# Modulated causal attention with rotary embedding, followed by a gated expert layer

A Trainium2 kernel in raw Bass, and a series of changes to it. Each change is traced through the code, then its result is given.

The kernel normalises and modulates the input, runs sixteen heads of causal attention, and finishes with an output projection and an expert layer. The heads form a software pipeline: in each 40-step slot the tensor engine scores and weighs head h, computes the score chunks behind the row maxima of head h+1 and projects head h+2. The scalar engine's `exponentiate` writes `prob` and `prob_hi` from `psS`, and the vector engine and GPSIMD share the subtractions that fill `prob_lo`. The tensor engine's `weigh` multiplies both halves with `v16` into `psV`. Counting semaphores order all of this: `Head.count` turns a head and a step into a cumulative count, offset by `CREDIT`.

## The inputs

The reference program's inputs, by name, type and shape:

~~~text
L0_attn_x: float32 [1, 2048, 128]
L0_attn_w_qkv: float32 [128, 16, 192]
L0_attn_b_qkv: float32 [16, 192]
L0_attn_w_out: float32 [16, 64, 128]
L0_attn_b_out: float32 [128]
L0_ffn_Wg: float32 [128, 8]
L0_ffn_bg: float32 [8]
L0_ffn_W1: float32 [8, 128, 512]
L0_ffn_b1: float32 [8, 512]
L0_ffn_W2: float32 [8, 512, 128]
L0_ffn_b2: float32 [8, 128]
L0_c: float32 [1, 128]
L0_wmod: float32 [128, 768]
~~~

## The kernel

This version passes the check below. Parts that the changes do not touch are left out, as marked.

~~~python
import math
from contextlib import ExitStack
import concourse.bass as bass
from concourse import mybir
F32 = mybir.dt.float32
F32R = mybir.dt.float32r
BF16 = mybir.dt.bfloat16
F16 = mybir.dt.float16
ALU = mybir.AluOpType
ACT = mybir.ActivationFunctionType
AX = mybir.AxisListType
P = 128
T = 2048
D = 128
H = 16
DH = 64
NT = T // P
TB = 512
NB = T // TB
TPB = TB // P
E = 8
HID = 512
HC = HID // P
EPS = 1e-5
QKW = 256
NEXT = 4
KA = DH + NEXT
KM = KA + 1
VW = DH + 1
NP = 6
LOW_LEAD = 1
LEAD = 3
SHIFT = math.log(32.0)
CREDIT = 64
STEPS = []
for _b in range(NB):
    for _kt in range(TPB * (_b + 1)):
        _d = max(0, _kt - TPB * _b)
        STEPS.append((_b, _kt, TB * _b + P * _d, TB - P * _d))
NS = len(STEPS)
BLOCK_END = [max(n for n, s in enumerate(STEPS) if s[0] == b) + 1 for b in range(NB)]
CHUNKS = []
for _qt in range(NT):
    for _k0 in range(0, P * (_qt + 1), TB):
        _n = min(TB, P * (_qt + 1) - _k0)
        CHUNKS.append((_qt, _k0, _n, _k0 + _n == P * (_qt + 1)))
NC = len(CHUNKS)
PROJ_AT = [1, 5, 8, 11]
TO_ROPE, TO_SUM, TO_HIGH, TO_LOW = 1, 2, 4, 5
SPLIT_AT = 20
MAX_FROM, MAX_TO = 9, 31
FINAL_AT = MAX_TO
LOW_BY = [int(j % 2 == 1 if j < 12 else j < MAX_TO) for j in range(NS)]
LOW_DONE = [LOW_BY[:_j + 1].count(LOW_BY[_j]) for _j in range(NS)]
LOW_ALL = [LOW_BY.count(0), LOW_BY.count(1)]
CHUNKS_AT = [[] for _ in range(NS)]
for _c in range(NC):
    CHUNKS_AT[MAX_FROM + _c * (MAX_TO - MAX_FROM) // NC].append(_c)
class Head:
    def __init__(self, pair, par):
        self.pair, self.par = pair, par
    def plus(self, n):
        k = self.par + n
        return Head(self.pair + k // 2, k % 2)
    def count(self, per, k):
        return self.pair * (2 * per) + (self.par * per + k + CREDIT)
    def turns(self, per):
        return self.pair * per + (per + CREDIT)
def wait(engine, semaphore, value):
    if not isinstance(value, int) or value > CREDIT:
        engine.wait_ge(semaphore, value)
def build(nc, x, c_col, wmod, cossin, ext, consts, wqk, bqk, wv, bv, wout, bout,
          wg, bg, w1, b1, w2, b2, out):
    ctx = ExitStack()
    with ctx:
        def sb(name, shape, dt):
            return ctx.enter_context(nc.sbuf_tensor(name, shape, dt))
        def ps(name):
            return ctx.enter_context(nc.psum_tensor(name, [P, 2, TB], F32))
        def sem(name):
            return ctx.enter_context(nc.semaphore(name))
        v_dram = nc.dram_tensor("v_scratch", [H, P, NT, 2, DH], F16).ap()
        att_dram = nc.dram_tensor("att_scratch", [T, H * DH], F32).ap()
        ext_dram = nc.dram_tensor("alibi_scratch", [H, 2, NEXT, T], F32R).ap()
        wt_dram = nc.dram_tensor("router_scratch", [E, T], F32).ap()
        psS, psM, psV, psJ = ps("psS"), ps("psM"), ps("psV"), ps("psJ")
        xt = sb("xt", [P, NT, D], F32)
        hTh = sb("hTh", [P, T], F32R)
        hTl = sb("hTl", [P, T], F32R)
        Kx = sb("Kx", [P, 2, T], F32R)
        Qx = sb("Qx", [P, 2, T], F32R)
        Kl = sb("Kl", [P, 2, T], F32R)
        Ql = sb("Ql", [P, 2, T], F32R)
        qk_parts = [sb("qk_parts_0", [P, 2, T], F32R), sb("qk_parts_1", [P, 2, T], F32R)]
        qk = sb("qk", [P, T], F32)
        rope_sin = sb("rope_sin", [P, 2, TB], F32)
        prob = sb("prob", [P, NP, TB], F32)
        cs = sb("cs", [P, 2, T], F32)
        wf = sb("wf", [P, 2, QKW], F32)
        wh = sb("wh", [P, 2, QKW], F32R)
        wl = sb("wl", [P, 2, QKW], F32R)
        bqk_sb = sb("bqk_sb", [P, 2, H], F32)
        v16 = sb("v16", [P, 2, NT, 2 * VW], F16)
        prob_hi = sb("prob_hi", [P, NP, TB], F16)
        prob_lo = sb("prob_lo", [P, NP, TB], F16)
        vscale = sb("vscale", [P, 4], F32)
        att = sb("att", [P, 2, NT, DH], F32)
        eye = sb("eye", [P, P], F32)
        eye16 = sb("eye16", [P, P], BF16)
        maskq = sb("maskq", [P, P], BF16)
        maskk = sb("maskk", [P, P], BF16)
        ones = sb("ones", [P, P], F32)
        mxp = sb("mxp", [P, NT, NB], F32)
        mx = sb("mx", [P, NT], F32)
        negm = sb("negm", [NT, P], F32R)
        rden = sb("rden", [P, TPB], F32)
        ccol = sb("ccol", [P, 4], F32)
        modc = sb("modc", [P, 8], F32)
        ga = sb("ga", [P, D], F32)
        stats = sb("stats", [P, NT, 6], F32)
        mv = sb("mv", [P, NT, 2], F32)
        rstd = sb("rstd", [P, NT], F32)
        brow = sb("brow", [1, 2, D], F32)
        bvc = sb("bvc", [P, 8], F32)
        wg_sb = sb("wg_sb", [P, E], F32)
        bg_sb = sb("bg_sb", [E, 2], F32)
        b1_sb = sb("b1_sb", [P, E * HC], F32)
        b2_sb = sb("b2_sb", [E, D], F32)
        wo_hi = sb("wo_hi", [P, 8 * D], F32R)
        wo_lo = sb("wo_lo", [P, 8 * D], F32R)
        qk_hi, qk_lo = qk_parts[0][:, 0, :], qk_parts[0][:, 1, :]
        stage = qk_parts[1][:].rearrange("p a b -> p (a b)").bitcast(F32)
        gtmp = prob[:, 4, 0:2 * D].rearrange("p (a b) -> p a b", b=D)
        x2 = prob[:, 5, 0:2 * D].rearrange("p (a b) -> p a b", b=D)
        xn2 = prob[:, 5, 2 * D:4 * D].rearrange("p (a b) -> p a b", b=D)
        masks = prob[:, 5, 0:2 * P].rearrange("p (a b) -> p a b", b=P)
        wo_f = stage[:, 0:8 * D]
        w_mod = prob[:, 0:2, :].rearrange("p a b -> p (a b)")[:, 0:6 * D]
        wv_f = att[:, 0, :, :].rearrange("p a b -> p (a b)")
        wv_abs = att[:, 1, :, :].rearrange("p a b -> p (a b)")
        k1h, k1l = (a[:].rearrange("p a b -> p (a b)") for a in (Kx, Qx))
        k2h, k2l = (a[:].rearrange("p a b -> p (a b)") for a in (Kl, Ql))
        w1_f = cs[:].rearrange("p a b -> p (a b)")
        w2_f = stage
        router = qk[0:E, :]
        h2 = prob[:, 0:NB, :].rearrange("p a b -> p (a b)")
        spread = [stage, cs[:].rearrange("p a b -> p (a b)")]
        acc, ctmp = rope_sin[:, 0, :], rope_sin[:, 1, :]
        gacc = att[:, 0, :, :].rearrange("p a b -> p (a b)")[:, 0:TB]
        s_ld = sem("setup_loaded")
        s_ld_tab = sem("tables_loaded")
# ... lines 152 to 220 left out
        ALL = {name: count * H + CREDIT for name, count in
               (("sc", NS), ("exp", NS), ("lo", NB), ("hi", NB), ("rope", 2 * NB), ("att", NB), ("neg", 1), ("pv", NS))}
        def slots(engine, slot):
            slot(Head(-1, 0), False, False, True)
            slot(Head(-1, 1), False, True, True)
            with engine.Fori(0, H // 2 - 1) as pair:
                slot(Head(pair, 0), True, True, True)
                slot(Head(pair, 1), True, True, True)
            slot(Head(H // 2 - 1, 0), True, True, False)
            slot(Head(H // 2 - 1, 1), True, False, False)
        def tiles(engine, step):
            step(Head(0, 0), True, False, False)
            step(Head(0, 1), True, True, False)
            with engine.Fori(1, NT // 2) as pair:
                step(Head(pair, 0), True, True, True)
                step(Head(pair, 1), True, True, True)
            step(Head(NT // 2, 0), False, True, True)
            step(Head(NT // 2, 1), False, False, True)
        def index(h):
            return h.pair * 2 + h.par
        def weights_low(engine, h, j):
            w = STEPS[j][3]
            wait(engine, s_exp, h.count(NS, j + 1))
            wait(engine, s_pv, h.count(NS, j + 1 - NP))
            engine.tensor_tensor(prob_lo[:, j % NP, 0:w], prob[:, j % NP, 0:w], prob_hi[:, j % NP, 0:w],
                                 ALU.subtract).then_inc(s_pl[LOW_BY[j]], 1)
        def hidden(buf, i):
            return buf[:, (i % 4) * TB:(i % 4 + 1) * TB]
        setup_loads = [
            (xt[:], x.rearrange("(n p) d -> p n d", p=P)), (ccol[:, 0:1], c_col), (w_mod, wmod),
            (eye[:], consts[:, 0, :]), (masks, consts[:, 1:3, :]), (wv_f, wv), (wo_f, wout), (bvc[:], bv), (brow[:, 0, :], bout),
            (bqk_sb[:], bqk), (wg_sb[:], wg), (bg_sb[:, 0:1], bg), (b1_sb[:], b1), (b2_sb[:], b2)]
        table_loads = [(stage[:, T:2 * T], ext.rearrange("h s r t -> (h s r) t")), (cs[:], cossin)]
        @block.vector
        def _(dve):
            n = [0]
            def link(ins, name=None):
                n[0] += 1
                ins.then_inc(s_v0, 1)
                dve.wait_ge(s_v0, n[0])
                if name:
                    mark[name] = n[0]
            link(dve.memset(ones[:], 1.0))
            link(dve.memset(mxp[:], -3.0e38))
            link(dve.memset(v16[:], 1.0))
            for par in range(2):
                link(dve.memset(Kx[64:96, par, :].bitcast(F32), 1.0), "ones")
            dve.wait_ge(s_ld, 16 * len(setup_loads))
            link(dve.tensor_copy(eye16[:], eye[:]))
            link(dve.tensor_copy(maskq[:], masks[:, 0, :]))
            link(dve.tensor_copy(maskk[:], masks[:, 1, :]))
            dve.wait_ge(s_a0, 1)
            link(dve.tensor_scalar(ccol[:, 2:3], ccol[:, 1:2], 1.0, None, ALU.add))
            link(dve.reciprocal(ccol[:, 3:4], ccol[:, 2:3]))
            link(dve.tensor_tensor(ccol[:, 1:2], ccol[:, 0:1], ccol[:, 3:4], ALU.mult))
            link(dve.tensor_scalar(gtmp[:, 0, :], ones[:], ccol[:, 1:2], None, ALU.mult), "silu")
            for t in range(NT):
                dve.bn_stats(stats[:, t, :], xt[:, t, :]).then_inc(s_v0, 1)
# ... lines 279 to 322 left out
            link(dve.tensor_reduce(vscale[:, 0:1], psM[:].rearrange("p a b -> p (a b)"), AX.X, ALU.max))
            link(dve.tensor_scalar(vscale[:, 1:2], vscale[:, 0:1], 1e-30, 2.0 ** -15, ALU.max, ALU.mult))
            link(dve.reciprocal(vscale[:, 2:3], vscale[:, 1:2]), "scale")
            dve.wait_ge(s_p0, 7)
            link(dve.tensor_tensor(brow[:, 1, :], psJ[0:1, 0, 0:D], brow[:, 0, :], ALU.add), "brow")
            link(dve.tensor_scalar(wo_f, wo_f, vscale[:, 1:2], None, ALU.mult), "wout")
            dve.wait_ge(s_a0, 7)
# ... lines 330 to 332 left out
            for t in range(NT):
                k = t % 2
                dve.wait_ge(s_vcopy_a, t + 1)
                if t >= 2:
                    dve.wait_ge(s_vst[k], 32 * (t // 2))
                dve.scalar_tensor_tensor(prob_lo[:, 2 * k:2 * k + 2, :], (psV if k else psM)[:],
                                         vscale[:, 2:3], prob_hi[:, 2 * k:2 * k + 2, :], ALU.mult,
                                         ALU.subtract).then_inc(s_vcopy_v, 1)
            dve.wait_ge(s_ld_tab, 16 * len(table_loads))
            def rope(g, b):
                t = slice(b * TB, (b + 1) * TB)
                wait(dve, s_proj, g.count(NB, b + 1))
                wait(dve, s_lo, g.count(NB, b + 1 - NB))
                dve.scalar_tensor_tensor(qk[:, t], psJ[:, 0, :], bqk_sb[:, 0, bass.ds(index(g), 1)],
                                         cs[:, 0, t], ALU.add, ALU.mult).then_inc(s_rope, 1)
                wait(dve, s_qk, g.count(NB, b - 1))
                dve.scalar_tensor_tensor(rope_sin[:, b % 2, :], psJ[:, 1, :],
                                         bqk_sb[:, 1, bass.ds(index(g), 1)], cs[:, 1, t],
                                         ALU.add, ALU.mult).then_inc(s_rope, 1)
            def reduce_chunk(g, c):
                qt, k0, w, _ = CHUNKS[c]
                wait(dve, s_mm, g.count(NC, c + 1))
                if c == 0:
                    wait(dve, s_m, g.count(1, 0))
                dve.tensor_reduce(mxp[:, qt, k0 // TB:k0 // TB + 1], psM[:, c % 2, 0:w], AX.X,
                                  ALU.max).then_inc(s_red, 1)
            def maxima(g):
                wait(dve, s_red, g.count(NC, NC))
                dve.tensor_reduce(mx[:], mxp[:], AX.X, ALU.max).then_inc(s_m, 1)
                wait(dve, s_mt, g.count(1, 1))
                wait(dve, s_mrow[g.plus(-1).par], g.plus(-1).turns(16))
                dve.tensor_scalar(negm[:], psM[0:NT, 0, 0:P], -1.0, SHIFT, ALU.mult,
                                  ALU.add).then_inc(s_neg, 1)
            def normalise(h, b):
                wait(dve, s_pv, h.count(NS, BLOCK_END[b]))
                wait(dve, s_att, h.count(NB, b))
                vals = psV[:, b % 2, 0:TPB * VW].rearrange("p (t w) -> p t w", w=VW)
                dve.reciprocal(rden[:], vals[:, :, DH]).then_inc(s_rden, 1)
                wait(dve, s_rden, h.count(NB, b + 1))
                if b == 0:
                    wait(dve, s_att_st[h.par], h.plus(-2).turns(16))
                dve.tensor_tensor(att[:, h.par, b * TPB:(b + 1) * TPB, :], vals[:, :, 0:DH],
                                  rden[:].unsqueeze(2).to_broadcast([P, TPB, DH]),
                                  ALU.mult).then_inc(s_att, 1)
            def slot(h, attend, maximum, project):
                for j in range(NS):
                    if attend and j + LOW_LEAD < NS and LOW_BY[j + LOW_LEAD] == 0:
                        weights_low(dve, h, j + LOW_LEAD)
                    if attend and j - 1 in BLOCK_END:
                        normalise(h, BLOCK_END.index(j - 1))
                    if project and j - TO_ROPE in PROJ_AT:
                        rope(h.plus(2), PROJ_AT.index(j - TO_ROPE))
                    if maximum:
                        for c in CHUNKS_AT[j]:
                            reduce_chunk(h.plus(1), c)
                        if j == FINAL_AT:
                            maxima(h.plus(1))
                if maximum and LOW_LEAD:
                    weights_low(dve, h.plus(1), 0)
                if attend:
                    normalise(h, NB - 1)
            slots(dve, slot)
            def low_tile(t):
                k = t.par
                wait(dve, s_ah, t.count(1, 1))
                wait(dve, s_y, t.count(1, -1))
                dve.tensor_tensor(qk_lo[:, k * 1024:(k + 1) * 1024],
                                  (psM if k else psS)[:].rearrange("p a b -> p (a b)"),
                                  qk_hi[:, k * 1024:(k + 1) * 1024], ALU.subtract).then_inc(s_al, 1)
            def norm_tile(t):
                k = t.par
                step = [0]
                def then(ins, needed=True):
                    step[0] += 1
                    ins.then_inc(s_x2, 1)
                    if needed:
                        wait(dve, s_x2, t.count(8, step[0]))
                wait(dve, s_y, t.count(1, 1))
                xcur = xt[:, bass.ds(index(t), 1), :].rearrange("p a b -> p (a b)")
                then(dve.tensor_tensor(gtmp[:, k, :], psV[:, k, 0:D], ga[:], ALU.mult))
                then(dve.tensor_tensor(x2[:, k, :], gtmp[:, k, :], xcur, ALU.add))
                then(dve.bn_stats(stats[:, k, :], x2[:, k, :]))
                then(dve.tensor_scalar(xcur, x2[:, k, :], 1.0, None, ALU.mult), False)
                then(dve.bn_aggr(mv[:, k, :], stats[:, k, :]))
                then(dve.tensor_scalar(rstd[:, k:k + 1], mv[:, k, 1:2], EPS, None, ALU.add))
                wait(dve, s_sq, t.count(1, 1))
                then(dve.reciprocal(rstd[:, k:k + 1], rstd[:, k:k + 1]))
                wait(dve, s_xT, t.count(1, -1))
                dve.tensor_scalar(xn2[:, k, :], x2[:, k, :], mv[:, k, 0:1], rstd[:, k:k + 1],
                                  ALU.subtract, ALU.mult).then_inc(s_x2, 1)
            def modulate_tile(t):
                wait(dve, s_xT, t.count(1, 1))
                dve.tensor_scalar(h2[:, bass.ds(index(t) * P, P)], psJ[:, t.par, 0:P], modc[:, 4:5],
                                  modc[:, 3:4], ALU.mult, ALU.add).then_inc(s_h2, 1)
            def tile_step(t, turn, project, modulate):
                if turn:
                    low_tile(t)
                if project:
                    norm_tile(t.plus(-1))
                if modulate:
                    modulate_tile(t.plus(-2))
# ... lines 434 to 443 left out
            def hidden_low(tb, i):
                wait(dve, s_hf, tb.count(E * HC, i + 1))
                wait(dve, s_hh, tb.count(E * HC, i + 1))
                wait(dve, s_dn, tb.count(E * HC, i - 3))
                dve.tensor_tensor(hidden(qk_lo, i), prob[:, i % 4, :], hidden(qk_hi, i),
                                  ALU.subtract).then_inc(s_hl, 1)
            def combine(tb, e):
                wait(dve, s_dn, tb.count(E * HC, HC * (e + 1)))
                wait(dve, s_c, tb.count(2 * E + 2, 2 * e + 1))
                dve.tensor_tensor(ctmp, psV[:, (e + 1) % 2, :], spread[tb.par][:, e * TB:(e + 1) * TB],
                                  ALU.mult).then_inc(s_c, 1)
                wait(dve, s_c, tb.count(2 * E + 2, 2 * e + 2))
                dve.tensor_tensor(acc, acc, ctmp, ALU.add).then_inc(s_c, 1)
            with dve.Fori(0, NB // 2) as pair:
                for k in range(2):
# ... lines 459 to 473 left out
                    xb = xt[:, bass.ds(index(tb) * TPB, TPB), :].rearrange("p a b -> p (a b)")
                    dve.tensor_tensor(xb, psJ[:, k, :], xb, ALU.add).then_inc(s_out, 1)
        @block.scalar
        def _(act):
            act.wait_ge(s_ld, 16 * len(setup_loads))
            act.activation(ccol[:, 1:2], ccol[:, 0:1], ACT.Exp, scale=-1.0).then_inc(s_a0, 1)
            act.wait_ge(s_ld_tab, 16 * len(table_loads))
            act.copy(Kl[:, 0, :], stage[:, T:2 * T]).then_inc(s_alibi, 1)
# ... lines 482 to 489 left out
            for t in range(NT):
                act.wait_ge(s_vproj, t + 1)
                k = t % 2
                if t >= 2:
                    act.wait_ge(s_vst[k], 32 * (t // 2))
                act.activation(prob_hi[:, 2 * k:2 * k + 2, :], (psV if k else psM)[:], ACT.Copy,
                               scale=vscale[:, 2:3]).then_inc(s_vcopy_a, 1)
            for par in range(2):
                act.wait_ge(s_vst[par], 32 * NT // 2)
            def weights_high(g):
                wait(act, s_w[g.par], g.turns(16))
                wait(act, s_proj, g.count(NB, -NB))
                act.copy(wh[:, g.par, :], wf[:, g.par, :]).then_inc(s_wh, 1)
            def high(g, b):
                t = slice(b * TB, (b + 1) * TB)
                wait(act, s_qk, g.count(NB, b + 1))
                if b == 0:
                    wait(act, s_kx[g.par], g.plus(-2).turns(64))
                    wait(act, s_kq[g.par], g.plus(-2).turns(64))
                act.copy(qk_parts[g.par][:, 0, t], qk[:, t]).then_inc(s_hi, 1)
            def exponentiate(h, j):
                w = STEPS[j][3]
                wait(act, s_sc, h.count(NS, j + 1))
                wait(act, s_pv, h.count(NS, j + 1 - NP))
                act.activation(prob[:, j % NP, 0:w], psS[:, j % 2, 0:w], ACT.Exp)
                act.activation(prob_hi[:, j % NP, 0:w], psS[:, j % 2, 0:w], ACT.Exp).then_inc(s_exp, 1)
            def slot(h, attend, maximum, project):
                for j in range(NS):
                    if attend:
                        exponentiate(h, j)
                    if project and j == SPLIT_AT:
                        weights_high(h.plus(3))
                    if project and j - TO_HIGH in PROJ_AT:
                        high(h.plus(2), PROJ_AT.index(j - TO_HIGH))
            weights_high(Head(0, 0))
            slots(act, slot)
            act.wait_ge(s_sc, ALL["sc"])
            act.wait_ge(s_ld_w1, 16)
            act.copy(k1h, w1_f).then_inc(s_fwh, 1)
            act.wait_ge(s_ld_w2, 16)
            act.copy(k2h, w2_f).then_inc(s_fwh, 1)
            def tile_step(t, turn, project, modulate):
                if turn:
                    k = t.par
                    wait(act, s_atT, t.count(1, 1))
                    wait(act, s_y, t.count(1, -1))
                    act.copy(qk_hi[:, k * 1024:(k + 1) * 1024],
                             (psM if k else psS)[:].rearrange("p a b -> p (a b)")).then_inc(s_ah, 1)
                if project:
                    n = t.plus(-1)
                    wait(act, s_x2, n.count(8, 6))
                    act.activation(rstd[:, n.par:n.par + 1], rstd[:, n.par:n.par + 1],
                                   ACT.Sqrt).then_inc(s_sq, 1)
# ... lines 543 to 562 left out
        def _(pool):
            pool.wait_ge(s_vproj, NT)
            def projection_weights_low(g):
                wait(pool, s_wh, g.count(1, 1))
                wait(pool, s_w[g.par], g.turns(16))
                wait(pool, s_proj, g.count(NB, -NB))
                pool.tensor_tensor(wl[:, g.par, :], wf[:, g.par, :], wh[:, g.par, :],
                                   ALU.subtract).then_inc(s_wl, 1)
            def sum_block(g, b):
                t = slice(b * TB, (b + 1) * TB)
                wait(pool, s_rope, g.count(2 * NB, 2 * b + 2))
                pool.tensor_tensor(qk[:, t], qk[:, t], rope_sin[:, b % 2, :], ALU.add).then_inc(s_qk, 1)
            def low_block(g, b):
                t = slice(b * TB, (b + 1) * TB)
                wait(pool, s_hi, g.count(NB, b + 1))
                if b == 0:
                    wait(pool, s_kx[g.par], g.plus(-2).turns(64))
                    wait(pool, s_kq[g.par], g.plus(-2).turns(64))
                pool.tensor_tensor(qk_parts[g.par][:, 1, t], qk[:, t], qk_parts[g.par][:, 0, t], ALU.subtract).then_inc(s_lo, 1)
            def slot(h, attend, maximum, project):
                for j in range(NS):
                    if attend and LOW_BY[j]:
                        weights_low(pool, h, j)
                    if project and j == SPLIT_AT:
                        projection_weights_low(h.plus(3))
                    if project and j - TO_SUM in PROJ_AT:
                        sum_block(h.plus(2), PROJ_AT.index(j - TO_SUM))
                    if project and j - TO_LOW in PROJ_AT:
                        low_block(h.plus(2), PROJ_AT.index(j - TO_LOW))
# ... lines 592 to 604 left out
        def _(pe):
# ... lines 606 to 612 left out
            for b in range(NB):
                if b >= 2:
                    pe.wait_ge(s_v0, mark["hT", b - 2])
                for t in range(TPB * b, TPB * (b + 1)):
                    pe.wait_ge(s_v0, mark["xn", t])
                    mm = pe.transpose(psS[:, b % 2, (t % TPB) * P:(t % TPB + 1) * P],
                                      qk[:, t * P:(t + 1) * P], eye[:])
                mm.then_inc(s_p0, 1)
            pe.wait_ge(s_v0, mark["bound"])
            for c in range(2):
                mm = pe.matmul(psM[:, c, :], gtmp[:, 0, :], wv_abs[:, c * TB:(c + 1) * TB],
                               start=True, stop=True)
            mm.then_inc(s_p0, 1)
            for c in range(8):
                mm = pe.matmul(psJ[0:1, 0, 0:D], bvc[:, c:c + 1], wo_f[:, c * D:(c + 1) * D],
                               start=(c == 0), stop=(c == 7))
            mm.then_inc(s_p0, 1)
            pe.wait_ge(s_v0, mark["wol"])
            for t in range(NT):
# ... lines 632 to 635 left out
                for c in range(2):
                    cc = slice(c * TB, (c + 1) * TB)
                    o = (psV if t % 2 else psM)[:, c, :]
                    pe.matmul(o, hTh[:, tt], qk_hi[:, cc], start=True, stop=False)
                    pe.matmul(o, hTh[:, tt], qk_lo[:, cc], start=False, stop=False)
                    mm = pe.matmul(o, hTl[:, tt], qk_hi[:, cc], start=False, stop=True)
                mm.then_inc(s_vproj, 1)
            pe.wait_ge(s_vcopy_a, NT)
            pe.wait_ge(s_vcopy_v, NT)
            pe.wait_ge(s_v0, mark["brow"])
            def project(g, b):
                t = slice(b * TB, (b + 1) * TB)
                if b == 0:
                    wait(pe, s_wh, g.count(1, 1))
                    wait(pe, s_wl, g.count(1, 1))
                wait(pe, s_rope, g.count(2 * NB, 2 * b))
                for half in range(2):
                    o, c = psJ[:, half, :], slice(half * P, (half + 1) * P)
                    pe.matmul(o, wh[:, g.par, c], hTh[:, t], start=True, stop=False)
                    pe.matmul(o, wl[:, g.par, c], hTh[:, t], start=False, stop=False)
                    mm = pe.matmul(o, wh[:, g.par, c], hTl[:, t], start=False, stop=True)
                mm.then_inc(s_proj, 1)
            def max_chunk(g, c):
                qt, k0, w, diagonal = CHUNKS[c]
                if c == 0:
                    wait(pe, s_kx[g.par], g.turns(64))
                    wait(pe, s_neg, g.count(1, 0))
                wait(pe, s_red, g.count(NC, c - 1))
                mm = pe.matmul(psM[:, c % 2, 0:w], Qx[0:KA, g.par, qt * P:(qt + 1) * P],
                               Kx[0:KA, g.par, k0:k0 + w], start=True, stop=True)
                if diagonal:
                    mm = pe.matmul(psM[:, c % 2, w - P:w], eye16[:], maskq[:], start=False, stop=True,
                                   skip_group_check=True)
                mm.then_inc(s_mm, 1)
            def turn_maxima(g):
                wait(pe, s_m, g.count(1, 1))
                pe.transpose(psM[0:NT, 0, 0:P], mx[:], eye[:]).then_inc(s_mt, 1)
            def score(h, j, place_next=False):
                b, kt, q0, w = STEPS[j]
                k = slice(kt * P, (kt + 1) * P)
                if j == 0:
                    wait(pe, s_kq[h.par], h.turns(64))
                    wait(pe, s_mrow[h.par], h.turns(16))
                if j == NS - 1 and place_next:
                    wait(pe, s_lo, h.plus(2).count(NB, NB))
                wait(pe, s_exp, h.count(NS, j - 1))
                o = psS[:, j % 2, 0:w]
                pe.matmul(o, Kx[0:KM, h.par, k], Qx[0:KM, h.par, q0:q0 + w], start=True, stop=False)
                if kt >= TPB * b:
                    pe.matmul(psS[:, j % 2, 0:P], eye16[:], maskk[:], start=False, stop=False,
                              skip_group_check=True)
                mm = pe.matmul(o, Kl[:, h.par, k], Ql[:, h.par, q0:q0 + w], start=False, stop=True)
                mm.then_inc(s_sc, 1)
            def weigh(h, j):
                b, kt, q0, w = STEPS[j]
                if j == 0:
                    wait(pe, s_v[h.par], h.turns(32))
                if kt == 0:
                    wait(pe, s_att, h.count(NB, b - 1))
                wait(pe, s_pl[LOW_BY[j]], h.count(LOW_ALL[LOW_BY[j]], LOW_DONE[j]))
                first = (q0 - b * TB) // P
                for t in range(first, TPB):
                    c = slice((t - first) * P, (t - first + 1) * P)
                    hi, lo = prob_hi[:, j % NP, c], prob_lo[:, j % NP, c]
                    v = v16[:, h.par, kt, :]
                    o = psV[:, b % 2, t * VW:(t + 1) * VW]
                    pe.matmul(o, hi, v[:, 0:VW], start=(kt == 0 and t == 0), stop=False,
                              skip_group_check=True)
                    pe.matmul(o[:, 0:DH], hi, v[:, VW:VW + DH], start=False, stop=False,
                              skip_group_check=True)
                    mm = pe.matmul(o, lo, v[:, 0:VW], start=False, stop=(kt == TPB * b + t),
                                   skip_group_check=True)
                mm.then_inc(s_pv, 1)
            def slot(h, attend, maximum, project_):
                for j in range(NS):
                    if attend:
                        if j + LEAD < NS:
                            score(h, j + LEAD, project_)
                        elif maximum:
                            score(h.plus(1), j + LEAD - NS)
                    if project_ and j in PROJ_AT:
                        project(h.plus(2), PROJ_AT.index(j))
                    if maximum:
                        for c in CHUNKS_AT[j]:
                            max_chunk(h.plus(1), c)
                    if attend:
                        weigh(h, j)
                    if maximum:
                        if j == FINAL_AT:
                            turn_maxima(h.plus(1))
                if maximum and not attend:
                    for j in range(LEAD):
                        score(h.plus(1), j)
            slots(pe, slot)
            pe.wait_ge(s_exp, ALL["exp"])
            pe.wait_ge(s_att, ALL["att"])
            pe.wait_ge(s_neg, ALL["neg"])
            def turn_tile(t):
                k = t.par
                wait(pe, s_at[k], t.turns(16))
                wait(pe, s_al, t.count(1, -1))
                for c in range(8):
                    mm = pe.transpose((psM if k else psS)[:, c // 4, (c % 4) * P:(c % 4 + 1) * P],
                                      qk[:, k * 1024 + c * P:k * 1024 + (c + 1) * P], eye[:])
                mm.then_inc(s_atT, 1)
            def out_tile(t):
                k = t.par
# ... lines 743 to 746 left out
                for c in range(8):
# ... lines 748 to 750 left out
                    pe.matmul(o, qk_hi[:, a], wo_lo[:, w], start=False, stop=False)
                    mm = pe.matmul(o, qk_lo[:, a], wo_hi[:, w], start=False, stop=(c == 7))
                mm.then_inc(s_y, 1)
            def turn_norm(t):
                wait(pe, s_x2, t.count(8, 8))
                wait(pe, s_h2, t.count(1, -1))
                pe.transpose(psJ[:, t.par, 0:P], xn2[:, t.par, :], eye[:]).then_inc(s_xT, 1)
            def tile_step(t, turn, project_, modulate):
                if turn:
                    turn_tile(t)
                if project_:
                    out_tile(t.plus(-1))
                if modulate:
                    turn_norm(t.plus(-2))
# ... lines 765 to 776 left out
            def hidden_scores(tb, i):
                t = bass.ds(index(tb) * TB, TB)
                w = slice(i * P, (i + 1) * P)
                o = (psS, psM)[i % 4 // 2][:, i % 2, :]
                wait(pe, s_hh, tb.count(E * HC, i - 3))
                pe.matmul(o, k1h[:, w], hTh[:, t], start=True, stop=False)
                pe.matmul(o, k1l[:, w], hTh[:, t], start=False, stop=False)
                pe.matmul(o, k1h[:, w], hTl[:, t], start=False, stop=True).then_inc(s_u, 1)
            def expert_out(tb, i):
                e, c = i // HC, i % HC
                w = slice(i * P, (i + 1) * P)
                o = psV[:, (e + 1) % 2, :]
                if c == 0:
                    wait(pe, s_c, tb.count(2 * E + 2, -4 if e == 0 else 1 if e == 1 else 2 * e - 2))
                wait(pe, s_hl, tb.count(E * HC, i + 1))
                pe.matmul(o, k2h[:, w], hidden(qk_hi, i), start=(c == 0), stop=False)
                pe.matmul(o, k2l[:, w], hidden(qk_hi, i), start=False, stop=False)
                mm = pe.matmul(o, k2h[:, w], hidden(qk_lo, i), start=False, stop=(c == HC - 1))
                mm.then_inc(s_dn, 1)
                return mm
            with pe.Fori(0, NB // 2) as pair:
                for k in range(2):
# ... lines 799 to 809 left out
                    for t in range(TPB):
                        mm = pe.transpose(psJ[:, k, t * P:(t + 1) * P], gacc[:, t * P:(t + 1) * P], eye[:])
                    mm.then_inc(s_yt, 1)
        @block.sync
        def _(sp):
            def fixed(value):
                return value if isinstance(value, int) else sp.snap(value)
# ... lines 817 to 837 left out
            def load_weights(g):
                n = fixed(index(g))
                wait(sp, s_wl, g.count(1, -1))
                sp.dma_start(wf[:, g.par, :], wqk[bass.ds(n, 1)].rearrange("a p c -> p (a c)")
                             ).then_inc(s_w[g.par], 16)
            def load_values(g):
                n = fixed(index(g))
                wait(sp, s_pv, g.count(NS, -NS))
                for part in range(2):
                    sp.dma_start(v16[:, g.par, :, part * VW:part * VW + DH],
                                 v_dram[bass.ds(n, 1), :, :, part, :].rearrange("a p t d -> p (a t) d")
                                 ).then_inc(s_v[g.par], 16)
            def place(g, attend):
                k = g.par
                n = fixed(index(g))
                if attend:
                    wait(sp, s_sc, g.count(NS, -NS))
                else:
                    wait(sp, s_lo, g.count(NB, NB))
# ... lines 857 to 860 left out
                for done, dst, src in ((s_kx, Kx[0:DH, k, :], hi[DH:P, :]), (s_kx, Qx[0:DH, k, :], hi[0:DH, :]),
                                       (s_kq, Kl[0:DH, k, :], lo[DH:P, :]), (s_kq, Kl[DH:P, k, :], hi[DH:P, :]),
                                       (s_kq, Ql[0:DH, k, :], hi[0:DH, :]), (s_kq, Ql[DH:P, k, :], lo[0:DH, :])):
                    sp.dma_start(dst.bitcast(F32), src.bitcast(F32)).then_inc(done[k], 16)
            def slot(h, attend, maximum, project):
                if project:
                    load_weights(h.plus(3))
                if maximum:
                    load_values(h.plus(1))
                    g = h.plus(1)
                    wait(sp, s_neg, g.count(1, 1))
                    sp.dma_start(Qx[KA:KM, g.par, :].bitcast(F32), negm[:].bitcast(F32)).then_inc(s_mrow[g.par], 16)
                if project:
                    place(h.plus(2), attend)
                if attend:
                    n = fixed(index(h) * DH)
                    wait(sp, s_att, h.count(NB, NB))
                    sp.dma_start(att_dram.rearrange("(n p) c -> p n c", p=P)[:, :, bass.ds(n, DH)],
                                 att[:, h.par, :, :]).then_inc(s_att_st[h.par], 16)
            load_weights(Head(0, 0))
            slots(sp, slot)
            sp.wait_ge(s_rope, ALL["rope"])
            sp.dma_start(w1_f, w1).then_inc(s_ld_w1, 16)
            sp.wait_ge(s_kx[1], 64 * H // 2 + CREDIT)
# ... lines 885 to 915 left out
def slopes():
    start = 2.0 ** (-8.0 / H)
    return [start * start ** i for i in range(H)]
def kernel(**inputs):
# ... lines 920 to 961 left out
    args = {k[3:]: nc.dram_tensor(k, v.shape, mybir.dt.from_np(v.dtype), kind="ExternalInput").ap()
            for k, v in arrays.items()}
    args["out"] = nc.dram_tensor("out", (T, D), F32, kind="ExternalOutput").ap()
# ... lines 965 to 968 left out
~~~

## The check

Each version is built for the chip and then run in the instruction-level simulator with its race detector on. The run must end, and the outputs must be finite and agree with the reference within bounds. A version can fail by a data race (a PSUM bank conflict among them), a semaphore race, a deadlock, NaN or inf, wrong values, a read of memory that it has not written, or a refusal by the build. The simulator fills memory that was never written with NaN and refuses most reads of bytes that still belong to an earlier tile.

## Change 1, to the kernel above

~~~diff
--- before.py
+++ after.py
@@ -27,7 +27,8 @@
 KA = DH + NEXT
 KM = KA + 1
 VW = DH + 1
-NP = 6
+NF = 4
+NP = 8
 LOW_LEAD = 1
 LEAD = 3
 SHIFT = math.log(32.0)
@@ -46,7 +47,7 @@
         CHUNKS.append((_qt, _k0, _n, _k0 + _n == P * (_qt + 1)))
 NC = len(CHUNKS)
 PROJ_AT = [1, 5, 8, 11]
-TO_ROPE, TO_SUM, TO_HIGH, TO_LOW = 1, 2, 4, 5
+TO_ROPE, TO_SUM, TO_HIGH, TO_LOW = 1, 2, 6, 7
 SPLIT_AT = 20
 MAX_FROM, MAX_TO = 9, 31
 FINAL_AT = MAX_TO
@@ -94,7 +95,7 @@
         qk_parts = [sb("qk_parts_0", [P, 2, T], F32R), sb("qk_parts_1", [P, 2, T], F32R)]
         qk = sb("qk", [P, T], F32)
         rope_sin = sb("rope_sin", [P, 2, TB], F32)
-        prob = sb("prob", [P, NP, TB], F32)
+        prob = sb("prob", [P, NF, TB], F32)
         cs = sb("cs", [P, 2, T], F32)
         wf = sb("wf", [P, 2, QKW], F32)
         wh = sb("wh", [P, 2, QKW], F32R)
@@ -130,10 +131,11 @@
         wo_lo = sb("wo_lo", [P, 8 * D], F32R)
         qk_hi, qk_lo = qk_parts[0][:, 0, :], qk_parts[0][:, 1, :]
         stage = qk_parts[1][:].rearrange("p a b -> p (a b)").bitcast(F32)
-        gtmp = prob[:, 4, 0:2 * D].rearrange("p (a b) -> p a b", b=D)
-        x2 = prob[:, 5, 0:2 * D].rearrange("p (a b) -> p a b", b=D)
-        xn2 = prob[:, 5, 2 * D:4 * D].rearrange("p (a b) -> p a b", b=D)
-        masks = prob[:, 5, 0:2 * P].rearrange("p (a b) -> p a b", b=P)
+        short = prob_hi[:, 4:8, :].rearrange("p a b -> p (a b)").bitcast(F32)
+        gtmp = short[:, 0:2 * D].rearrange("p (a b) -> p a b", b=D)
+        x2 = short[:, 2 * D:4 * D].rearrange("p (a b) -> p a b", b=D)
+        xn2 = short[:, 4 * D:6 * D].rearrange("p (a b) -> p a b", b=D)
+        masks = short[:, 2 * P:4 * P].rearrange("p (a b) -> p a b", b=P)
         wo_f = stage[:, 0:8 * D]
         w_mod = prob[:, 0:2, :].rearrange("p a b -> p (a b)")[:, 0:6 * D]
         wv_f = att[:, 0, :, :].rearrange("p a b -> p (a b)")
@@ -242,7 +244,7 @@
             w = STEPS[j][3]
             wait(engine, s_exp, h.count(NS, j + 1))
             wait(engine, s_pv, h.count(NS, j + 1 - NP))
-            engine.tensor_tensor(prob_lo[:, j % NP, 0:w], prob[:, j % NP, 0:w], prob_hi[:, j % NP, 0:w],
+            engine.tensor_tensor(prob_lo[:, j % NP, 0:w], prob[:, j % NF, 0:w], prob_hi[:, j % NP, 0:w],
                                  ALU.subtract).then_inc(s_pl[LOW_BY[j]], 1)
         def hidden(buf, i):
             return buf[:, (i % 4) * TB:(i % 4 + 1) * TB]
@@ -511,7 +513,9 @@
                 w = STEPS[j][3]
                 wait(act, s_sc, h.count(NS, j + 1))
                 wait(act, s_pv, h.count(NS, j + 1 - NP))
-                act.activation(prob[:, j % NP, 0:w], psS[:, j % 2, 0:w], ACT.Exp)
+                g, i = (h, j - NF) if j >= NF else (h.plus(-1), j - NF + NS)
+                wait(act, s_pl[LOW_BY[i]], g.count(LOW_ALL[LOW_BY[i]], LOW_DONE[i]))
+                act.activation(prob[:, j % NF, 0:w], psS[:, j % 2, 0:w], ACT.Exp)
                 act.activation(prob_hi[:, j % NP, 0:w], psS[:, j % 2, 0:w], ACT.Exp).then_inc(s_exp, 1)
             def slot(h, attend, maximum, project):
                 for j in range(NS):
~~~

The change shrinks `prob` to `NF` = 4 slots, grows `prob_hi` and `prob_lo` to eight, moves `gtmp`, `x2`, `xn2` and `masks` into `prob_hi`, and runs `high` and `low_block` two steps later. Two things are to be checked: whether the new `s_pl` wait in `exponentiate` covers every read of the `prob` slot without closing a cycle, and whether the `short` views never overlap live `prob_hi` data.

`weights_low` for step j reads `prob[:, j % NF, 0:w]` and then raises `s_pl`; `exponentiate` rewrites a slot after the `LOW_DONE` count of the step four back. `NS` = 40 divides by 4 and 8, so slots line up across heads; steps 36 to 39 give counts 12 to 15 of 15. At tensor step k, `score` k+3 needs exponential k+1, hence subtraction k-3 and `weigh` k-7. That subtraction stands in vector step k-4 or GPSIMD step k-3. Work ahead of it needs tensor steps up to k-5, `high` from scalar steps up to k-5, or `weights_high` from scalar steps up to k-4, all ahead of exponential k+1. Nothing points forward.

`short` is `prob_hi` slots 4 to 7: `gtmp` in 4, `x2` and `masks` in 5, `xn2` in 6. Setup's value copies use slots 0 to 3. Every `score` follows `pe.wait_ge(s_vcopy_v, NT)` and the `gtmp` matmul, so setup readers finish before any exponential. Later, `norm_tile` waits on `s_y`, raised after all `weigh` calls and `ALL["exp"]`. Per partition `prob` loses 4096 bytes; `prob_hi` and `prob_lo` gain 2048 each.

Verdict: it passes the check.

Result: the version passed the check.

## Change 2, on top of change 1

~~~diff
--- before.py
+++ after.py
@@ -46,11 +46,14 @@
         _n = min(TB, P * (_qt + 1) - _k0)
         CHUNKS.append((_qt, _k0, _n, _k0 + _n == P * (_qt + 1)))
 NC = len(CHUNKS)
-PROJ_AT = [1, 5, 8, 11]
-TO_ROPE, TO_SUM, TO_HIGH, TO_LOW = 1, 2, 6, 7
+PROJ_AT = [1, 4, 7, 10]
+TO_ROPE, TO_SUM, TO_HIGH, TO_LOW = 2, 3, 7, 8
 SPLIT_AT = 20
-MAX_FROM, MAX_TO = 9, 31
-FINAL_AT = MAX_TO
+MAX_FROM, MAX_TO = 9, 30
+FINAL_AT, TURN_AT, NEGATE_AT = MAX_TO, MAX_TO + 1, MAX_TO + 2
+WIDE_FROM = 12
+CHUNK_BANK = [_c % 2 if _c < WIDE_FROM else _c % 4 for _c in range(NC)]
+CHUNK_PREV = [max([_p for _p in range(_c) if CHUNK_BANK[_p] == CHUNK_BANK[_c]], default=-1) for _c in range(NC)]
 LOW_BY = [int(j % 2 == 1 if j < 12 else j < MAX_TO) for j in range(NS)]
 LOW_DONE = [LOW_BY[:_j + 1].count(LOW_BY[_j]) for _j in range(NS)]
 LOW_ALL = [LOW_BY.count(0), LOW_BY.count(1)]
@@ -246,6 +249,8 @@
             wait(engine, s_pv, h.count(NS, j + 1 - NP))
             engine.tensor_tensor(prob_lo[:, j % NP, 0:w], prob[:, j % NF, 0:w], prob_hi[:, j % NP, 0:w],
                                  ALU.subtract).then_inc(s_pl[LOW_BY[j]], 1)
+        def chunk_scores(c):
+            return (psM, psJ)[CHUNK_BANK[c] // 2][:, CHUNK_BANK[c] % 2, :]
         def hidden(buf, i):
             return buf[:, (i % 4) * TB:(i % 4 + 1) * TB]
         setup_loads = [
@@ -356,11 +361,12 @@
                 wait(dve, s_mm, g.count(NC, c + 1))
                 if c == 0:
                     wait(dve, s_m, g.count(1, 0))
-                dve.tensor_reduce(mxp[:, qt, k0 // TB:k0 // TB + 1], psM[:, c % 2, 0:w], AX.X,
+                dve.tensor_reduce(mxp[:, qt, k0 // TB:k0 // TB + 1], chunk_scores(c)[:, 0:w], AX.X,
                                   ALU.max).then_inc(s_red, 1)
             def maxima(g):
                 wait(dve, s_red, g.count(NC, NC))
                 dve.tensor_reduce(mx[:], mxp[:], AX.X, ALU.max).then_inc(s_m, 1)
+            def negate(g):
                 wait(dve, s_mt, g.count(1, 1))
                 wait(dve, s_mrow[g.plus(-1).par], g.plus(-1).turns(16))
                 dve.tensor_scalar(negm[:], psM[0:NT, 0, 0:P], -1.0, SHIFT, ALU.mult,
@@ -389,8 +395,12 @@
                             reduce_chunk(h.plus(1), c)
                         if j == FINAL_AT:
                             maxima(h.plus(1))
-                if maximum and LOW_LEAD:
-                    weights_low(dve, h.plus(1), 0)
+                        if j == NEGATE_AT:
+                            negate(h.plus(1))
+                if maximum:
+                    for j in range(LOW_LEAD):
+                        if LOW_BY[j] == 0:
+                            weights_low(dve, h.plus(1), j)
                 if attend:
                     normalise(h, NB - 1)
             slots(dve, slot)
@@ -659,16 +669,19 @@
                     pe.matmul(o, wl[:, g.par, c], hTh[:, t], start=False, stop=False)
                     mm = pe.matmul(o, wh[:, g.par, c], hTl[:, t], start=False, stop=True)
                 mm.then_inc(s_proj, 1)
-            def max_chunk(g, c):
+            def max_chunk(g, c, projecting):
                 qt, k0, w, diagonal = CHUNKS[c]
                 if c == 0:
                     wait(pe, s_kx[g.par], g.turns(64))
                     wait(pe, s_neg, g.count(1, 0))
-                wait(pe, s_red, g.count(NC, c - 1))
-                mm = pe.matmul(psM[:, c % 2, 0:w], Qx[0:KA, g.par, qt * P:(qt + 1) * P],
+                if CHUNK_PREV[c] >= 0:
+                    wait(pe, s_red, g.count(NC, CHUNK_PREV[c] + 1))
+                elif CHUNK_BANK[c] >= 2 and projecting:
+                    wait(pe, s_rope, g.plus(1).count(2 * NB, 2 * NB))
+                mm = pe.matmul(chunk_scores(c)[:, 0:w], Qx[0:KA, g.par, qt * P:(qt + 1) * P],
                                Kx[0:KA, g.par, k0:k0 + w], start=True, stop=True)
                 if diagonal:
-                    mm = pe.matmul(psM[:, c % 2, w - P:w], eye16[:], maskq[:], start=False, stop=True,
+                    mm = pe.matmul(chunk_scores(c)[:, w - P:w], eye16[:], maskq[:], start=False, stop=True,
                                    skip_group_check=True)
                 mm.then_inc(s_mm, 1)
             def turn_maxima(g):
@@ -720,12 +733,14 @@
                     if project_ and j in PROJ_AT:
                         project(h.plus(2), PROJ_AT.index(j))
                     if maximum:
-                        for c in CHUNKS_AT[j]:
-                            max_chunk(h.plus(1), c)
+                        for c in CHUNKS_AT[j][:1]:
+                            max_chunk(h.plus(1), c, project_)
                     if attend:
                         weigh(h, j)
                     if maximum:
-                        if j == FINAL_AT:
+                        for c in CHUNKS_AT[j][1:]:
+                            max_chunk(h.plus(1), c, project_)
+                        if j == TURN_AT:
                             turn_maxima(h.plus(1))
                 if maximum and not attend:
                     for j in range(LEAD):
~~~

The change spreads later maximum chunks over `psM` and `psJ`, shifts the projection steps, moves some `max_chunk` calls after `weigh`, and splits `negate` from `maxima`. Two things are to be checked: whether `project` and `max_chunk` never hold the same `psJ` bank at once, within a slot and across slots, and whether `maxima`, `turn_maxima` and `negate` can each be reached by the in-order engines.

Chunks 0 to 13 stay in `psM`; chunks 14 and 15, at step 16, are the first in `psJ`, while the last `project` is at step 10. Both have `CHUNK_PREV` -1, so in a projecting slot they wait for all eight `s_rope` increments. The last `rope`, in vector step 12, needs tensor step 10's `project`, so the wait is attainable. Later chunks wait for the reduction of their bank's previous chunk. The next slot's `project` stands behind `turn_maxima`, whose `s_m` wait follows all 40 reductions. In the slot without projection, the preceding slot's `s_rope` and `s_m` waits already cover both banks.

The last chunk is at step 29, so `maxima` in vector step 30 finds `s_red` attainable. `turn_maxima` follows `weigh` 31, whose subtraction is queued in vector step 30 ahead of `maxima`. `negate`, in vector step 32, follows subtractions 32 and 33; these need scores issued in tensor steps 29 and 30. Its `s_mt` comes from tensor step 31, and its `s_neg` keeps the next head's chunk 0 off `psM` bank 0.

Verdict: it passes the check.

Result: the version passed the check.

## Change 3, to the kernel above

~~~diff
--- before.py
+++ after.py
@@ -29,7 +29,7 @@
 VW = DH + 1
 NP = 6
 LOW_LEAD = 1
-LEAD = 3
+LEAD = 4
 SHIFT = math.log(32.0)
 CREDIT = 64
 STEPS = []
~~~

The change raises `LEAD` from 3 to 4, so the tensor engine issues each `score` one step further ahead of `weigh`. Two things are to be checked: whether the `s_exp` wait in `score` never depends, through the `s_pv` wait in `exponentiate`, on a `weigh` queued behind it, and whether the next head's first `score` finds `s_mrow` and `s_kq` reachable one step earlier.

At tensor step k, `score` k+4 waits for exponential k+2, whose `s_pv` count of k-3 names `weigh` k-4. The tensor engine has already issued `weigh` k-1, so no circle forms. The next head's first `score` now stands at step 36. Its `s_mrow` follows `maxima` and `turn_maxima` at step 31, and its `s_kq` follows a `place` issued in the preceding slot. Both are reachable.

The slot index restarts with each head. `NS` = 40 leaves remainder 4 with `NP` = 6, so step 36 uses slot 0 and the next head's step 0 uses slot 0 again, four steps later. `LOW_BY[36]` is 0: the vector engine's subtraction reads `prob` slot 0. The next head's `exponentiate` 0 waits on `s_pv` with `count(NS, -5)`, which covers `weigh` only through step 34. Its `s_sc` wait covers what precedes that `score`. The Trainium skill's TensorE page says matmuls complete in program order, but `weigh` 36 now comes after it, so the cover ends at `weigh` 35.

The first activation can overwrite `prob` during subtraction 36; the second likewise exposes `prob_hi`.

Verdict: it fails with a data race.

Result: the version failed with a data race.

~~~text
RaceCondition: Single-core race (core 0)
WRITE(prob) without proper synchronization with prior op READ(prob) which is DVE instruction #239, but this WRITE is only synchronized with DVE instructions through #238.
Prior Instruction I-730 : DVE TensorTensor wait:S[step_weighted]>=R[DVE_tmp_727] out=[dt.float16@prob_lo_set:[[3072, 128], [1, 512]]] in=[dt.float32@prob_set:[[3072, 128], [1, 512]], dt.float16@prob_hi_set:[[3072, 128], [1, 512]]] op=AluOpType.subtract  update:S[step_low_by_vector]++1
Current Instruction I-2438 : ACT Activation wait:S[step_weighted]>=R[Activation_tmp_2398] out=[dt.float32@prob_set:[[3072, 128], [1, 512]]] in=[dt.float32@psS_set:[[1024, 128], [1, 512]], 0, 1, 0] func=ActivationFunctionType.Exp 
~~~

## Change 4, to the kernel above

~~~diff
--- before.py
+++ after.py
@@ -28,8 +28,8 @@
 KM = KA + 1
 VW = DH + 1
 NP = 6
-LOW_LEAD = 1
-LEAD = 3
+LOW_LEAD = 0
+LEAD = 5
 SHIFT = math.log(32.0)
 CREDIT = 64
 STEPS = []
~~~

The change sets `LOW_LEAD` to 0 and `LEAD` to 5, so the vector engine runs `weights_low` in its own step and `score` runs five steps ahead. Two things are to be checked: whether `score`, `exponentiate` and `weigh` can all advance with six `NP` slots at that distance, and whether every even-`LOW_BY` step, step 0 of each head included, gets exactly one `weights_low` before its `weigh` needs it.

At tensor step k, `score` k+5 waits for exponential k+3, whose `s_pv` count of k-2 names `weigh` k-3. That is already issued, so the three stages advance. With `LOW_LEAD` 0 the vector slot calls `weights_low` at its own step for 0, 2, 4, 6, 8, 10 and 31 to 39, and `if maximum and LOW_LEAD:` is false. That gives 15 calls, matching `LOW_ALL[0]`; step 0 is served once, behind the previous head's last `normalise`.

The remaining fact is the head boundary. `NS` = 40 is not a multiple of `NP` = 6: step 36 occupies slot 0, and the next head's step 0 takes slot 0 again, four steps later. Its `exponentiate` waits on `s_pv` for 35 of the earlier head's weighings, through step 34. Its `score` is issued in tensor step 35, ahead of both `weigh` 35 and `weigh` 36, so `s_sc` adds no later weighing.

Subtraction 36 runs on the vector engine and reads `prob` slot 0. Neither wait covers it, so the first `ACT.Exp` may overwrite its input; the second may do the same to `prob_hi`.

Verdict: it fails with a data race.

Result: the version failed with a data race.

~~~text
RaceCondition: Single-core race (core 0)
WRITE(prob) without proper synchronization with prior op READ(prob) which is DVE instruction #239, but this WRITE is only synchronized with DVE instructions through #237.
Prior Instruction I-733 : DVE TensorTensor wait:S[step_weighted]>=R[DVE_tmp_730] out=[dt.float16@prob_lo_set:[[3072, 128], [1, 512]]] in=[dt.float32@prob_set:[[3072, 128], [1, 512]], dt.float16@prob_hi_set:[[3072, 128], [1, 512]]] op=AluOpType.subtract  update:S[step_low_by_vector]++1
Current Instruction I-2439 : ACT Activation wait:S[step_weighted]>=R[Activation_tmp_2399] out=[dt.float32@prob_set:[[3072, 128], [1, 512]]] in=[dt.float32@psS_set:[[1024, 128], [1, 512]], 0, 1, 0] func=ActivationFunctionType.Exp 
~~~

## Change 5, to the kernel above

~~~diff
--- before.py
+++ after.py
@@ -28,8 +28,8 @@
 KM = KA + 1
 VW = DH + 1
 NP = 6
-LOW_LEAD = 1
-LEAD = 3
+LOW_LEAD = 0
+LEAD = 4
 SHIFT = math.log(32.0)
 CREDIT = 64
 STEPS = []
~~~

The change sets `LOW_LEAD` to 0 and `LEAD` to 4, moving the vector engine's `weights_low` one step later and each `score` one step earlier. Two things are to be checked: whether `weigh` never waits on a `weights_low` queued behind a `reduce_chunk`, `maxima` or `normalise` that needs that `weigh`, and whether the scores issued across a head boundary wait only on `s_exp` and `s_mrow` counts already attainable.

Where `LOW_BY[j]` is 0, vector step j starts with `weights_low` j, ahead of that step's `normalise`, `reduce_chunk` and `maxima`. The `normalise` calls at steps 5, 13 and 25 need weighings through 3, 11 and 23. A `reduce_chunk` needs a `max_chunk` that precedes its own step's `weigh`. `maxima` needs `turn_maxima`, which follows `weigh` 31, and subtraction 31 is queued before `maxima`. No `weigh` is caught behind its consumer.

The next head's scores 0 to 3 are issued in tensor steps 36 to 39. They wait for 39 and 40 exponentials of the old head, then 1 and 2 of the new. The new head's first two exponentials need old weighings only through 34 and 35, and `s_mrow` follows step 31, so the counts are attainable.

Slot ownership is another matter. With `NP` = 6, old step 36 and new step 0 both use `prob` slot 0, since 36 is a multiple of 6. New `exponentiate` 0 has `s_pv` through `weigh` 34 and, through `s_sc`, tensor work through `weigh` 35. `weigh` 36 follows that `score`. Vector subtraction 36 can still be reading when `ACT.Exp` writes `prob`, and `prob_hi` after it.

Verdict: it fails with a data race.

Result: the version failed with a data race.

~~~text
RaceCondition: Single-core race (core 0)
WRITE(prob) without proper synchronization with prior op READ(prob) which is DVE instruction #239, but this WRITE is only synchronized with DVE instructions through #238.
Prior Instruction I-733 : DVE TensorTensor wait:S[step_weighted]>=R[DVE_tmp_730] out=[dt.float16@prob_lo_set:[[3072, 128], [1, 512]]] in=[dt.float32@prob_set:[[3072, 128], [1, 512]], dt.float16@prob_hi_set:[[3072, 128], [1, 512]]] op=AluOpType.subtract  update:S[step_low_by_vector]++1
Current Instruction I-2439 : ACT Activation wait:S[step_weighted]>=R[Activation_tmp_2399] out=[dt.float32@prob_set:[[3072, 128], [1, 512]]] in=[dt.float32@psS_set:[[1024, 128], [1, 512]], 0, 1, 0] func=ActivationFunctionType.Exp 
~~~
